# A change to a kernel

A Trainium2 kernel in raw Bass. Each change is traced through the code before it is run; then its result is given, and at the end why.

## The inputs

From the reference program:

~~~python
kernel_name = 'mk_perceiver_d1_seqx_r4_9be328'
~~~

The reference program's inputs, by name, type and shape:

~~~text
x: float32 [16, 64, 256]
ctx_1024: float32 [16, 1601, 256]
L0_xattn_Wq: float32 [256, 256]
L0_xattn_bq: float32 [256]
L0_xattn_Wk: float32 [256, 256]
L0_xattn_bk: float32 [256]
L0_xattn_Wv: float32 [256, 256]
L0_xattn_bv: float32 [256]
L0_xattn_Wo: float32 [256, 256]
L0_xattn_bo: float32 [256]
L0_attn_Wqkv: float32 [256, 768]
L0_attn_bqkv: float32 [768]
L0_attn_Wout: float32 [256, 256]
L0_attn_bout: float32 [256]
L0_ffn_wg: float32 [256, 8]
L0_ffn_W: float32 [8, 256, 256]
L0_ffn_b: float32 [8, 256]
~~~

## The kernel

This version passes the check below. Parts that the changes do not touch are left out, as marked.

~~~python
import numpy as np
import concourse.bass as bass
from concourse import mybir
from contextlib import ExitStack
P = 128
D = 256
KT = D // P
HEADS = 16
DH = D // HEADS
B = 16
SQ = 64
SK = 1601
NCH = -(-SK // P)
SKP = SK + SK % 2
LAST = SK - (NCH - 1) * P
HP = HEADS // 2
TILES = B * SQ // P
E = 8
CAP = B * SQ // E
EPS = 1e-5
VW = 66
OW = 65
NPAR = 4
NSB = 2
QSENT = 16 * 3 * 4
LANES = 2
ROUNDS = TILES // LANES
C_ID, C_TRI, C_MASK, C_J, C_DESC, C_ROPE = 0, 128, 256, 264, 266, 274
NCONST = C_ROPE + 2 * DH
NPIECE = -(-SK // 512)
KUNITS = KT * NPIECE
VUNITS = -(-NCH // 2)
NKV = KUNITS + VUNITS
FULL = SK // 512
MUNITS = 2 * (4 * FULL + 1)
NM = MUNITS + 2
KV_SLOTS = [[0, 1], [2, 3], [8, 9], [4, 5], [6], [10, 7], [], [11], [12], [13], [], [], [14]]
M_COUNT = [0, 0, 0, 3, 1, 2, 2, 4, 4, 3, 2, 2, 3]
M_SLOTS = [list(range(sum(M_COUNT[:k]), sum(M_COUNT[:k + 1]))) for k in range(NCH)]
PE_ORDER, PE_FIRST = '0mKm1mwWKm', 'K0RmmKm1wKWm'
DVE_ORDER, DVE_FIRST = 'mpammKmK', 'KmapmKKmm'
ACT_ORDER, ACT_FIRST = '0K1K', 'KR0K1K'
LOW_AT = [0, 0, 0, 4]
SHIFT_SLOT = 10
SHIFT_POS = [M_SLOTS[SHIFT_SLOT][0], NM - 1]
def max_unit(m):
    half, nth = divmod(m, 4 * FULL + 1)
    if nth < 4 * FULL:
        return [(0, 4 * half + nth // FULL, nth % FULL)]
    rest = SK - FULL * 512
    return [(j * rest, 4 * half + j, FULL) for j in range(4)]
def q_at(hp):
    return 2 * (hp % 4) + hp // 4
def front_pos(m):
    return m + (m >= SHIFT_POS[0])
KV_POS = {u: n for n, u in enumerate(u for slot in KV_SLOTS for u in slot)}
GPS_CHUNKS = [2, 4, 5, 6, 7, 8, 9, 10, 11, 12]
DVE_CHUNKS = [k for k in range(NCH) if k not in GPS_CHUNKS]
LAST_GPS = [0, 3, 6, 9]
LAST_DVE = [k for k in range(NCH) if k not in LAST_GPS]
def piece(n):
    return n * 512, min(512, SK - n * 512)
def keys_of(k):
    return k * P, (P if k < NCH - 1 else LAST)
ONES2 = float(np.array([0x3F803F80], np.uint32).view(np.float32)[0])
class Step:
    def __init__(self, i, u):
        self.i, self.u, self.par = i, u, u % 2
        self.front = i is not None or u < B
        self.attend = i is not None or 1 <= u <= B
        self.tail = i is not None or u >= 2
    def at(self, n, c):
        return n * self.u + c if self.i is None else self.i * (2 * n) + (n * self.u + c)
    def half(self, c):
        return self.u // 2 + c if self.i is None else self.i + (self.u // 2 + c)
def low_chunks(step, back):
    last = step.i is None and step.u - back == B - 1
    return (LAST_GPS, LAST_DVE) if last else (GPS_CHUNKS, DVE_CHUNKS)
def wait(eng, sem, step, n, c):
    if step.i is None and n * step.u + c <= 0:
        return
    assert n * step.u + c > 0
    eng.wait_ge(sem, step.at(n, c))
def run_steps(emit, last):
    for u in range(last):
        emit(Step(None, u))
def last_use(k, slots_now, slots_before):
    for j in range(k - 1, -1, -1):
        if slots_now[j] == slots_now[k]:
            return j
    n = len(slots_before)
    for j in range(n - 1, -1, -1):
        if slots_before[j] == slots_now[k]:
            return j - n
    raise ValueError(k)
S_BANK = [h % NSB for h in range(2 * NCH)]
P_SLOT = [[(k + par) % NPAR for k in range(NCH)] for par in range(2)]
S_PREV = [last_use(h, S_BANK, S_BANK) for h in range(2 * NCH)]
P_PREV = [[last_use(k, P_SLOT[par], P_SLOT[1 - par]) for k in range(NCH)] for par in range(2)]
def build(nc, x, ctxT, wqT, wkT, wvT, bqk, woT, wqkv, wout, brows, wg, weT, be, consts, ones2, out):
    f32, bf16 = mybir.dt.float32, mybir.dt.bfloat16
    ALU, ACT, AX = mybir.AluOpType, mybir.ActivationFunctionType, mybir.AxisListType
    ctx = ExitStack()
    with ctx:
        def sb(name, shape, dt=f32):
            return ctx.enter_context(nc.sbuf_tensor(name, shape, dt))
        def sem(name):
            return ctx.enter_context(nc.semaphore(name))
        cst = sb("cst", [P, NCONST])
        ident, tri = cst[:, C_ID:C_ID + P], cst[:, C_TRI:C_TRI + P]
        mask8, jmask = cst[:, C_MASK:C_MASK + 8], cst[:, C_J:C_J + 2]
# ... lines 112 to 114 left out
        half_neg = sb("half_neg", [P, TILES])
        x_all = sb("x_all", [P, TILES * D])
# ... lines 117 to 121 left out
        kstack = [sb(f"kstack{p}", [P, HP, SKP], bf16) for p in range(2)]
        vstack = [sb(f"vstack{p}", [P, NCH, HP, VW], bf16) for p in range(2)]
        qstack = [sb(f"qstack{p}", [P, HP, P], bf16) for p in range(2)]
        prob = [sb(f"prob{p}", [P, HP * P]) for p in range(NPAR)]
        plow = [sb(f"plow{p}", [P, HP * P], bf16) for p in range(NPAR)]
# ... lines 127 to 133 left out
        w_f = [att_all[:, n * KT * D:(n + 1) * KT * D].rearrange("p (k n) -> p k n", k=KT) for n in range(2)]
        w_hi = [sb(f"w_hi{n}", [P, KT, D], bf16) for n in range(2)]
        w_lo = [sb(f"w_lo{n}", [P, KT, D], bf16) for n in range(2)]
        bcol = sb("bcol", [P, 2, KT])
        bq4 = sb("bq4", [P, KT])
        wq_sb = prob[0][:, 0:KT * D].rearrange("p (k n) -> p k n", k=KT)
        h0 = prob[1][:, :].rearrange("p (t n) -> p t n", n=D)
        h0T = [cbuf[1][:, k, 0:B * SQ] for k in range(KT)]
        qT = [prob[2], prob[3]]
        qhi = [plow[0], plow[1]]
        qlo = [plow[2], plow[3]]
        qbd_hi = kstack[1][:, 0:4, :].rearrange("p a n -> p (a n)")[:, 0:B * 2 * P]\
            .rearrange("p (b t c) -> p b t c", b=B, t=KT)
        qbd_lo = kstack[1][:, 4:8, :].rearrange("p a n -> p (a n)")[:, 0:B * 2 * P]\
            .rearrange("p (b t c) -> p b t c", b=B, t=KT)
        q_dram = nc.dram_tensor("q_stacked", [B, 96, HP, P], bf16, kind="Internal").ap()
        st0 = sb("st0", [P, TILES, 6])
        mv0 = sb("mv0", [P, TILES, 2])
        ve0 = sb("ve0", [P, TILES])
        rs0 = sb("rs0", [P, TILES])
        wo_sb = sb("wo_sb", [P, KT, D])
        wqkv_sb = sb("wqkv_sb", [P, KT, 3 * D])
        wqkv_low = sb("wqkv_low", [P, KT, 3 * D], bf16)
        wout_sb = sb("wout_sb", [P, KT, D])
        wg_sb = sb("wg_sb", [P, KT, E])
        be_sb = sb("be_sb", [E, D])
        brow = sb("brow", [P, 6, D])
# ... lines 161 to 167 left out
        def carve(n):
            r = min(r for r in range(len(rooms)) if used[r] + n <= rooms[r].shape[1])
            used[r] += n
            return rooms[r][:, used[r] - n:used[r]]
# ... lines 172 to 184 left out
        def lane_tiles(name, shape):
            return [sb(f"{name}_{n}", shape) for n in lanes]
# ... lines 187 to 190 left out
        before = lane_tiles("before", [P, E])
# ... lines 192 to 194 left out
        ps_kv = ctx.enter_context(nc.psum_tensor("ps_kv", [P, 2, 512], f32))
        ps_front = ctx.enter_context(nc.psum_tensor("ps_front", [P, 2, 512], f32))
        ps_score = ctx.enter_context(nc.psum_tensor("ps_score", [P, NSB, 512], f32))
        ps_out = ctx.enter_context(nc.psum_tensor("ps_out", [P, 2, 512], f32))
        f_bank = [[pair[:, n, :] for n in range(2)] for pair in (ps_kv, ps_front)]
        b_bank = [[pair[:, n, :] for n in range(2)] for pair in (ps_score, ps_out)]
        ld_ones, qhi_rdy, qbd_hi_rdy = sem("ld_ones"), sem("qhi_rdy"), sem("qbd_hi_rdy")
        ld_x, ld_c, ld_w, ld_wq, ld_b, ld_t, ld_e = (
            sem(n) for n in ("ld_x", "ld_c", "ld_w", "ld_wq", "ld_b", "ld_t", "ld_e"))
        ones_set, chain0, ve0_rdy, rs0_rdy = (sem(n) for n in ("ones_set", "chain0", "ve0_rdy", "rs0_rdy"))
        fills_set = sem("fills_set")
        h0_rdy, h0T_ps, h0T_rdy, q_ps, qbd_lo_rdy, q_sent, w_rdy = (
            sem(n) for n in ("h0_rdy", "h0T_ps", "h0T_rdy", "q_ps", "qbd_lo_rdy", "q_sent", "w_rdy"))
        c_loaded = [sem("c_loaded0"), sem("c_loaded1")]
        q_loaded = sem("q_loaded")
# ... lines 210 to 233 left out
        def added(p, n):
            return p * E + n
        def values(eng, p, back=0):
            due = [p * LANES + (n + 1 - back * LANES) for n in lanes]
            return due if isinstance(p, int) else [eng.snap(value) for value in due]
        def rounds(eng, emit):
            emit(0, values(eng, 0), None)
            with eng.Fori(1, ROUNDS) as p:
                emit(p, values(eng, p), values(eng, p, 1))
            emit(ROUNDS, None, values(eng, ROUNDS, 1))
        block = ctx.enter_context(nc.Block())
        def high(a):
            return a.bitcast(bf16)[:, 1::2]
        def kv_bank(step, u):
            return ps_kv[:, (KV_POS[u] + NKV * step.par) % 2, :]
        def c_high(par, k, n0, n):
            return cbuf[par][:, k, :].bitcast(bf16)[:, 2 * n0 + 1:2 * (n0 + n):2]
        def p_high(slot, c0, n):
            return prob[slot][:, :].bitcast(bf16)[:, 2 * c0 + 1:2 * (c0 + n):2]
        @block.sync
        def _(sp):
            sp.dma_start(x_all[:, :].rearrange("p (t d) -> p t d", t=TILES),
                         x.rearrange("(t p) d -> p t d", p=P)).then_inc(ld_x, 16)
            sp.dma_start(wq_sb, wqT.rearrange("(k p) n -> p k n", p=P)).then_inc(ld_wq, 16)
            sp.dma_start(cbuf[0][:, :, :], ctxT[0].rearrange("(k p) n -> p k n", p=P)).then_inc(c_loaded[0], 16)
            def steps(step):
                par = step.par
                now, nxt = step.at(1, 0), step.at(1, 2)
                wait(sp, score_done, step, 2 * NCH, -2 * NCH)
                src = q_dram[bass.ds(now, 1)] if step.i is not None else q_dram[step.u:step.u + 1]
                sp.dma_start(qstack[par][0:96, :, :], src[0]).then_inc(q_loaded, 16)
                for t in range(KT):
                    wait(sp, kv_free, step, NKV, KV_POS[NPIECE * (t + 1) - 1] + 1)
                    for r in range(4):
                        for g, src in enumerate((khigh, klow, khigh)):
                            sp.dma_start(kstack[par][32 * g:32 * g + 32, 4 * t + r, 0:SK],
                                         src[32 * r:32 * r + 32, t, 0:SK]).then_inc(k_stacked[4 * t + r], 16)
                if step.i is not None or step.u + 2 < B:
                    wait(sp, kv_done, step, NKV, NKV)
                    src = ctxT[nxt] if step.i is None else ctxT[bass.ds(nxt, 1)][0]
                    sp.dma_start(cbuf[par][:, :, :], src.rearrange("(k p) n -> p k n", p=P))\
                        .then_inc(c_loaded[par], 16)
            sp.dma_start(kstack[0][96:98, :, :].rearrange("p a n -> p (a n)").bitcast(f32), ones2).then_inc(ld_ones, 16)
            sp.wait_ge(q_ps, 4)
            sp.dma_start(cbuf[1][:, :, :], ctxT[1].rearrange("(k p) n -> p k n", p=P)).then_inc(c_loaded[1], 16)
            sp.wait_ge(qbd_hi_rdy, 2)
            for g, parts in enumerate((qbd_hi, qbd_hi, qbd_lo)):
                if g == 2:
                    sp.wait_ge(qbd_lo_rdy, 2)
                for r in range(4):
                    sp.dma_start(q_dram[:, 32 * g:32 * g + 32, 2 * r:2 * r + 2, :].rearrange("b q t c -> q b (t c)"),
                                 parts[32 * r:32 * r + 32, :, :, :].rearrange("q b t c -> q b (t c)"))\
                        .then_inc(q_sent, 16)
            sp.wait_ge(q_sent, QSENT)
            sp.dma_start(kstack[1][96:98, :, :].rearrange("p a n -> p (a n)").bitcast(f32), ones2).then_inc(ld_ones, 16)
            run_steps(steps, B)
            sp.wait_ge(kv_done, NKV * B)
            for k in range(KT):
                sp.dma_start(we_sb[k].rearrange("p (e n) -> p e n", e=E),
                             weT.rearrange("e (k p) n -> k p e n", p=P)[k]).then_inc(ev["out"] if k else ld_e, 16)
            with sp.Fori(0, ROUNDS) as p:
                due = values(sp, p)
                for n in lanes:
                    row = sp.snap(p * (LANES * P) + n * P)
                    sp.wait_ge(ev["y"], due[n])
                    sp.wait_ge(ld_x, 16)
                    sp.dma_start(out[bass.ds(row, P), :], b_y[n]).then_inc(ev["out"], 16)
            sp.wait_ge(ev["out"], 16 * TILES + 16)
        @block.gpsimd
        def _(pool):
            nc.gpsimd.memset(ones_f[:, :], 1.0).then_inc(ones_set, 1)
            nc.gpsimd.memset(half_neg[:, :], -0.5).then_inc(ones_set, 1)
            pool.dma_start(cst[:, :], consts).then_inc(ld_c, 16)
            pool.dma_start(w_f[0][:, :, :], wkT.rearrange("(k p) n -> p k n", p=P)).then_inc(ld_w, 16)
            pool.dma_start(w_f[1][:, :, :], wvT.rearrange("(k p) n -> p k n", p=P)).then_inc(ld_w, 16)
            pool.dma_start(bcol[:, :, :], bqk).then_inc(ld_b, 16)
            pool.wait_ge(ones_set, 2)
            pool.wait_ge(ve0_rdy, 1)
            nc.gpsimd.tensor_tensor(rs0[:, :], ve0[:, :], half_neg[:, :], ALU.pow).then_inc(rs0_rdy, 1)
            pool.dma_start(wo_sb[:, :, :], woT.rearrange("(k p) n -> p k n", p=P)).then_inc(ld_t, 16)
            pool.dma_start(wqkv_sb[:, :, :], wqkv.rearrange("(k p) n -> p k n", p=P)).then_inc(ld_t, 16)
            pool.dma_start(wout_sb[:, :, :], wout.rearrange("(k p) n -> p k n", p=P)).then_inc(ld_t, 16)
            pool.dma_start(wg_sb[:, :, :], wg.rearrange("(k p) n -> p k n", p=P)).then_inc(ld_t, 16)
            pool.dma_start(be_sb[:, :], be).then_inc(ld_t, 16)
            pool.dma_start(brow[:, :, :].rearrange("p a n -> p (a n)"), brows.partition_broadcast(P)).then_inc(ld_t, 16)
            def low_context(par, quarter):
                k, (a, n) = quarter // 2, ((0, 801), (801, 800))[quarter % 2]
                nc.gpsimd.tensor_tensor(clow[par][:, k, a:a + n], cbuf[par][:, k, a:a + n], c_high(par, k, a, n),
                                        ALU.subtract).then_inc(clow_done, 1)
            pool.wait_ge(c_loaded[0], 16)
            for quarter in range(4):
                low_context(0, quarter)
            pool.wait_ge(ld_t, 16 * 6)
            for k in range(KT):
                nc.gpsimd.tensor_tensor(wqkv_low[:, k, :], wqkv_sb[:, k, :], high(wqkv_sb[:, k, :]), ALU.subtract)\
                    .then_inc(wqkv_rdy, 1)
            def steps(step):
                par = step.par
                if step.i is not None or step.u + 1 < B:
                    pool.wait_ge(c_loaded[1 - par], ctx_value(step))
                    wait(pool, kv_done, step, NKV, 0)
                    for quarter in range(4):
                        if LOW_AT[quarter] == 0 or not step.attend:
                            low_context(1 - par, quarter)
                if step.attend:
                    b = 1 - par
                    for nth, k in enumerate(low_chunks(step, 1)[0]):
                        if step.i is not None or step.u + 1 < B:
                            for quarter in range(4):
                                if nth and LOW_AT[quarter] == nth:
                                    low_context(1 - par, quarter)
                        _, n = keys_of(k)
                        slot = P_SLOT[b][k]
                        wait(pool, exp_done, step, 2 * NCH, 2 * k + 2 - 2 * NCH)
                        wait(pool, pv_done, step, NCH, P_PREV[b][k] + 1 - NCH)
                        nc.gpsimd.tensor_tensor(plow[slot][0:n, :], prob[slot][0:n, :], p_high(slot, 0, HP * P)[0:n],
                                                ALU.subtract).then_inc(plow_gps, 1)
            def ctx_value(step):
                loads = 16 * ((step.u + 1) // 2 + 1)
                return loads if step.i is None else step.i * 16 + loads
            run_steps(steps, B + 2)
            def inverse_roots(a, due):
                for n in lanes:
                    pool.wait_ge(ev["var" + a], due[n])
                    nc.gpsimd.tensor_tensor(rs[a][n][:, :], ve[a][n][:, :], half_neg[:, 0:1], ALU.pow)\
                        .then_inc(ev["rs" + a], 1)
            def low_rows(a, low, rows, high_rows, due):
                for n in lanes:
                    pool.wait_ge(ev[f"h{a}H"], due[n])
                    nc.gpsimd.tensor_tensor(flat3(low[n]), flat3(rows[n]), flat3(high_rows[n]), ALU.subtract)\
                        .then_inc(ev[f"h{a}L"], 1)
            def emit(p, front, back):
# ... lines 366 to 379 left out
                if front:
# ... lines 381 to 389 left out
                    for n in lanes:
                        pool.wait_ge(ev["x1"], front[n])
                        if back:
                            pool.wait_ge(ev["x2"], back[n])
                        nc.gpsimd.tensor_tensor(b_res[n], f_x[n], brow[:, 5, :], ALU.add).then_inc(ev["res"], 1)
            pool.wait_ge(att_done, 2 * B)
            rounds(pool, emit)
        @block.tensor
        def _(pe):
            pe.wait_ge(ld_c, 16)
            for t in range(TILES):
                pe.wait_ge(h0_rdy, t + 1)
                if t >= 2:
                    pe.wait_ge(h0T_rdy, t - 1)
                for k in range(KT):
                    mm = nc.tensor.transpose(ps_front[:, t % 2, k * P:(k + 1) * P],
                                             h0[:, t % 4, k * P:(k + 1) * P], ident)
                mm.then_inc(h0T_ps, 1)
            pe.wait_ge(ld_wq, 16)
            pe.wait_ge(h0T_rdy, TILES)
            for o in range(KT):
                for half in range(2):
                    for k, hT in enumerate(h0T):
                        mm = nc.tensor.matmul(ps_score[:, half, :] if o == 0 else ps_out[:, half, :],
                                              wq_sb[:, k, o * P:(o + 1) * P], hT[:, half * 512:half * 512 + 512],
                                              start=(k == 0), stop=(k == KT - 1))
                    mm.then_inc(q_ps, 1)
            pe.wait_ge(w_rdy, 4)
            def project(step, u):
                par = step.par
# ... lines 420 to 439 left out
            def max_scores(step, m):
                par = step.par
                ps = ps_front[:, front_pos(m) % 2, :]
                bank_free(step, front_pos(m))
                if m == 0:
                    wait(pe, q_loaded, step, 16, 16)
                for at, hp, n in max_unit(m):
                    n0, nn = piece(n)
                    if n == 0:
# ... lines 449 to 452 left out
            def bank_free(step, pos, back=0):
                pos, back = (pos - 2, back) if pos >= 2 else (pos - 2 + NM, back + 1)
                if pos in SHIFT_POS:
                    wait(pe, shift_copied, step, 2, SHIFT_POS.index(pos) + 1 - 2 * back)
                else:
                    wait(pe, m_free, step, MUNITS, pos - (pos > SHIFT_POS[0]) + 1 - MUNITS * back)
            def shift_rows(step, half, back):
                wait(pe, shift_ready, step, 2, half + 1 - 2 * back)
                bank_free(step, SHIFT_POS[half], back)
                for j in range(4):
                    mm = nc.tensor.matmul(ps_front[96:98, SHIFT_POS[half] % 2, j * P:(j + 1) * P],
                                          mparts[:, 4 * half + j, :], ident_bf[:, :], start=True, stop=True,
                                          tile_position=(0, 96))
                mm.then_inc(shift_done, 1)
# ... lines 467 to 501 left out
            def steps(step):
                def weigh_part(k, half):
                    if k >= 2 and step.attend:
                        weigh(step, k - 2, 1, half)
                    if k < 2 and step.tail:
                        weigh(step, NCH - 2 + k, 2, half)
                for k in range(NCH):
                    ms = list(M_SLOTS[k]) if step.front else []
                    kv = list(KV_SLOTS[k]) if step.front else []
                    if k == 0 and step.front:
                        pe.wait_ge(c_loaded[step.par], step.half(1) * 16)
                        wait(pe, clow_done, step, 4, 4)
                    if k == 0 and step.i is None and step.u == 1:
                        pe.wait_ge(fills_set, 2)
                        pe.wait_ge(ld_ones, 32)
                    if k == SHIFT_SLOT and step.front:
                        shift_rows(step, 0, 0)
                    for what in PE_FIRST if k == 0 else PE_ORDER:
                        if what == "m" and ms:
                            max_scores(step, ms.pop(0))
                        if what == "K" and kv:
                            project(step, kv.pop(0))
                        if what == "R" and step.attend:
                            shift_rows(step, 1, 1)
                        if what in "01" and step.attend:
                            score_half(step, 2 * k + int(what))
                        if what in "wW":
                            weigh_part(k, "wW".index(what))
            run_steps(steps, B + 2)
            def transposes(dst, src, need, done, value):
                pe.wait_ge(ev[need], value)
                for j in range(src.shape[1] // P):
                    mm = nc.tensor.transpose(dst[:, j * P:(j + 1) * P], src[:, j * P:(j + 1) * P], ident)
                mm.then_inc(ev[done], 1)
            def product(dst, lhsT, rhs, done):
                for k in range(KT):
                    mm = nc.tensor.matmul(dst, lhsT[:, k, :], rhs(k), start=(k == 0), stop=(k == KT - 1))
                mm.then_inc(done, 1)
            def product3(dst, rows_high, rows_low, w, w_low, done, low_event, value):
                for k in range(KT):
                    for part, rhs in enumerate((high(w(k)), w_low(k))):
                        nc.tensor.matmul(dst, rows_high[:, k, :], rhs, start=(k == 0 and part == 0), stop=False)
                pe.wait_ge(ev[low_event], value)
                for k in range(KT):
                    mm = nc.tensor.matmul(dst, rows_low[:, k, :], high(w(k)), start=False, stop=(k == KT - 1))
                mm.then_inc(done, 1)
            def experts(n, pair, value):
                if pair == 0:
                    pe.wait_ge(ev["h2H"], value)
                cols = slice(2 * pair * D, 2 * (pair + 1) * D)
                product3(b_bank[n][pair % 2], b_high[n], b_low[n], lambda k: we_sb[k][:, cols],
                         lambda k: we_low[k][:, cols], e_ps[pair], "h2L", value)
# ... lines 554 to 631 left out
            rounds(pe, emit)
        @block.scalar
        def _(act):
            for t in range(TILES):
                act.wait_ge(h0T_ps, t + 1)
                for k, hT in enumerate(h0T):
                    cp = nc.scalar.copy(hT[:, t * P:(t + 1) * P], ps_front[:, t % 2, k * P:(k + 1) * P])
                cp.then_inc(h0T_rdy, 1)
            act.wait_ge(qhi_rdy, 1)
            for o in range(KT):
                for j in range(2):
                    cp = nc.scalar.activation(qbd_hi[:, :, o, j * SQ:(j + 1) * SQ],
                                              qhi[o][:, :].rearrange("p (b q) -> p b q", b=B), ACT.Copy,
                                              scale=jmask[:, j:j + 1])
                cp.then_inc(qbd_hi_rdy, 1)
            def high_part(step, u):
                par = step.par
                wait(act, kv_done, step, NKV, KV_POS[u] + 1)
                if u < KUNITS:
                    t, n = divmod(u, NPIECE)
                    n0, nn = piece(n)
                    if n == 0:
                        for r in range(4):
                            wait(act, k_stacked[4 * t + r], step, 48, 0)
                    nc.scalar.activation(khigh[:, t, n0:n0 + nn], kv_bank(step, u)[:, 0:nn], ACT.Identity,
                                         bias=bcol[:, 1, t:t + 1]).then_inc(high_done, 1)
                else:
                    c0 = 2 * (u - KUNITS)
                    nch = min(2, NCH - c0)
                    rows = P if c0 + nch < NCH else LAST
                    if u == KUNITS:
                        wait(act, pv_done, step, NCH, -NCH)
                    nc.scalar.copy(vstack[par][0:rows, c0:c0 + nch, :, 0:32],
                                   kv_bank(step, u)[0:rows, 0:nch * D].rearrange("p (c h d) -> p c h d", c=nch, h=HP))\
                        .then_inc(high_done, 1)
            def exponentials(step, h):
                k, e = divmod(h, 2)
                b = 1 - step.par
                _, nn = keys_of(k)
                slot = P_SLOT[b][k]
                wait(act, score_done, step, 2 * NCH, h + 1 - 2 * NCH)
                if e == 0:
                    wait(act, pv_done, step, NCH, P_PREV[b][k] + 1 - NCH)
                nc.scalar.activation(prob[slot][0:nn, e * 512:e * 512 + 512], ps_score[0:nn, S_BANK[h], :], ACT.Exp)\
                    .then_inc(exp_done, 1)
            def copy_shift(step, half, back):
                wait(act, shift_done, step, 2, half + 1 - 2 * back)
                nc.scalar.copy(qstack[(step.par + back) % 2][96:98, half::2, :],
                               ps_front[96:98, SHIFT_POS[half] % 2, :].rearrange("p (h c) -> p h c", h=4))\
                    .then_inc(shift_copied, 1)
            def steps(step):
                for k in range(NCH):
                    kv = list(KV_SLOTS[k]) if step.front else []
                    if k == SHIFT_SLOT and step.front:
                        copy_shift(step, 0, 0)
                    if k == 2 and step.tail:
                        wait(act, pv_done, step, NCH, -NCH)
                        nc.scalar.copy(osb2[:, :, :], ps_out[:, :, 0:4 * OW]).then_inc(out_copied, 1)
                    for what in ACT_FIRST if k == 0 else ACT_ORDER:
                        if what == "K" and kv:
                            high_part(step, kv.pop(0))
                        if what == "R" and step.attend:
                            copy_shift(step, 1, 1)
                        if what in "01" and step.attend:
                            exponentials(step, 2 * k + int(what))
            run_steps(steps, B + 2)
            def evacuate(dst, src, need, done, value):
                act.wait_ge(ev[need], value)
                nc.scalar.copy(dst, src).then_inc(ev[done], 1)
            def transposed(rows, src, name, due, high_rows=None):
                for n in lanes:
                    evacuate(flat3(rows[n]), src[n][:, 0:D], name + "T_ps", name + "T", due[n])
                    if high_rows:
                        nc.scalar.copy(flat3(high_rows[n]), src[n][:, 0:D]).then_inc(ev[name + "H"], 1)
            def emit(p, front, back):
                if back:
# ... lines 708 to 728 left out
                for n in lanes if front else ():
                    for g in range(2):
                        act.wait_ge(ev[f"pT_ps{g}"], front[n])
                        cp = nc.scalar.copy(flat3(pT[n])[:, g * 512:(g + 1) * 512], f_bank[n][g])
                    cp.then_inc(ev["pT"], 1)
            rounds(act, emit)
        @block.vector
        def _(dve):
            count = [0]
            def link(ins):
                count[0] += 1
                ins.then_inc(chain0, 1)
                dve.wait_ge(chain0, count[0])
            for p in range(2):
                nc.vector.memset(vstack[p][:, :, :, 64:66], 1.0).then_inc(fills_set, 1)
            dve.wait_ge(ld_x, 16)
            for t in range(TILES):
                st = nc.vector.bn_stats(st0[:, t, :], x_all[:, t * D:(t + 1) * D])
            link(st)
            for t in range(TILES):
                ag = nc.vector.bn_aggr(mv0[:, t, :], st0[:, t, :])
            link(ag)
            nc.vector.tensor_scalar_add(ve0[:, :], mv0[:, :, 1], EPS).then_inc(ve0_rdy, 1)
            dve.wait_ge(ld_b, 16)
            nc.vector.tensor_scalar_mul(bq4[:, :], bcol[:, 0, :], DH ** -0.5)
            dve.wait_ge(ld_c, 16)
            nc.vector.tensor_copy(ident_bf[:, :], ident)
            dve.wait_ge(rs0_rdy, 1)
            for t in range(TILES):
                if t >= 4:
                    dve.wait_ge(h0T_ps, t - 3)
                nc.vector.tensor_scalar(h0[:, t % 4, :], x_all[:, t * D:(t + 1) * D], mv0[:, t, 0:1], rs0[:, t:t + 1],
                                        ALU.subtract, ALU.mult).then_inc(h0_rdy, 1)
            dve.wait_ge(ld_w, 32)
            for n in range(2):
                nc.vector.tensor_copy(w_hi[n][:, :, :], w_f[n][:, :, :]).then_inc(w_rdy, 1)
            dve.wait_ge(w_rdy, 2)
            for n in range(2):
                nc.vector.tensor_tensor(w_lo[n][:, :, :], w_f[n][:, :, :], w_hi[n][:, :, :], ALU.subtract)\
                    .then_inc(w_rdy, 1)
            for o in range(KT):
                for half in range(2):
                    dve.wait_ge(q_ps, 2 * o + half + 1)
                    last = nc.vector.tensor_scalar(
                        qT[o][:, half * 512:half * 512 + 512], ps_score[:, half, :] if o == 0 else ps_out[:, half, :],
                        DH ** -0.5, bq4[:, o:o + 1], ALU.mult, ALU.add)
            link(last)
            for o in range(KT):
                last = nc.vector.tensor_copy(qhi[o][:, :], qT[o][:, :])
            last.then_inc(qhi_rdy, 1)
            dve.wait_ge(qhi_rdy, 1)
            for o in range(KT):
                last = nc.vector.tensor_tensor(qlo[o][:, :], qT[o][:, :], qhi[o][:, :], ALU.subtract)
            link(last)
            for o in range(KT):
                for j in range(2):
                    last = nc.vector.tensor_scalar(qbd_lo[:, :, o, j * SQ:(j + 1) * SQ],
                                                   qlo[o][:, :].rearrange("p (b q) -> p b q", b=B),
                                                   jmask[:, j:j + 1], None, ALU.mult)
                last.then_inc(qbd_lo_rdy, 1)
            nc.vector.memset(before[0][:, :], 0.0).then_inc(ev["before"], 1)
            def low_prob(step, k):
                b = 1 - step.par
                _, nn = keys_of(k)
                slot = P_SLOT[b][k]
                wait(dve, exp_done, step, 2 * NCH, 2 * k + 2 - 2 * NCH)
                wait(dve, pv_done, step, NCH, P_PREV[b][k] + 1 - NCH)
                nc.vector.tensor_tensor(plow[slot][0:nn, :], prob[slot][0:nn, :], p_high(slot, 0, HP * P)[0:nn],
                                        ALU.subtract).then_inc(plow_dve, 1)
            def low_part(step, u):
                par = step.par
# ... lines 800 to 816 left out
            def maximum(step, m):
                wait(dve, m_done, step, MUNITS, m + 1)
                ps = ps_front[:, front_pos(m) % 2, :]
                unit = max_unit(m)
                _, hp, n = unit[0]
                _, nn = piece(n)
                nc.vector.reduce_max(maxes[:, hp:hp + len(unit), n],
                                     ps[:, 0:len(unit) * nn].rearrange("p (h k) -> p h k", k=nn), AX.X).then_inc(m_free, 1)
                if m % (MUNITS // 2) == MUNITS // 2 - 1:
                    shift(step, m // (MUNITS // 2))
# ... lines 827 to 851 left out
            def steps(step):
                for k in range(NCH):
                    ms = list(M_SLOTS[k]) if step.front else []
                    kv = list(KV_SLOTS[k]) if step.front else []
                    for what in DVE_FIRST if k == 0 else DVE_ORDER:
                        if what == "m" and ms:
                            maximum(step, ms.pop(0))
                        if what == "K" and kv:
                            low_part(step, kv.pop(0))
                        if what == "p" and step.attend and k >= 1 and k - 1 in low_chunks(step, 1)[1]:
                            low_prob(step, k - 1)
                        if what == "a" and k == 3 and step.tail:
                            attended(step)
                if step.attend and NCH - 1 in low_chunks(step, 1)[1]:
                    low_prob(step, NCH - 1)
            run_steps(steps, B + 2)
            def tt(out_, a, b, op, done, value, need=()):
                for name in need:
                    dve.wait_ge(ev[name], value)
                nc.vector.tensor_tensor(out_, a, b, op).then_inc(ev[done], 1)
            def moments(n, a, x_rows, value):
                dve.wait_ge(ev["x" + a], value)
                nc.vector.bn_stats(stats[a][n][:, :], x_rows).then_inc(ev["stats" + a], 1)
                dve.wait_ge(ev["stats" + a], value)
                nc.vector.tensor_copy(spare[n][:, :], x_rows[:, 0:1])
                nc.vector.bn_aggr(mv[a][n][:, :], stats[a][n][:, :]).then_inc(ev["agg" + a], 1)
                dve.wait_ge(ev["agg" + a], value)
                nc.vector.tensor_scalar_add(ve[a][n][:, :], mv[a][n][:, 1:2], EPS).then_inc(ev["var" + a], 1)
            def normalised(n, a, x_rows, dst, value):
                dve.wait_ge(ev["rs" + a], value)
                nc.vector.tensor_scalar(dst, x_rows, mv[a][n][:, 0:1], rs[a][n][:, :], ALU.subtract, ALU.mult)\
                    .then_inc(ev["h" + a], 1)
# ... lines 884 to 903 left out
            def count(n, due):
                tt(before[(n + 1) % LANES][:, :], before[n][:, :], mask[n][:, :], ALU.add, "before", due[n],
                   ("mask", "before"))
            def weights(n, due):
                dve.wait_ge(ev["ex"], due)
                nc.vector.reciprocal(gate[n][:, :], lsum[n][:, :]).then_inc(ev["gate"], 1)
                dve.wait_ge(ev["loc_ps"], due)
                nc.vector.scalar_tensor_tensor(keep[n][:, :], locations(n), float(CAP), mask[n][:, :], ALU.is_lt,
                                               ALU.mult).then_inc(ev["keep"], 1)
                dve.wait_ge(ev["keep"], due)
                dve.wait_ge(ev["gate"], due)
                nc.vector.tensor_scalar(wgt[n][:, :], keep[n][:, :], gate[n][:, :], None, ALU.mult).then_inc(ev["wgt"], 1)
# ... lines 916 to 1017 left out
_INS = ["x", "ctxT", "wqT", "wkT", "wvT", "bqk", "woT", "wqkv", "wout", "brows", "wg", "weT", "be", "consts", "ones2"]
# ... lines 1019 to 1032 left out
def kernel(**inputs):
# ... lines 1034 to 1053 left out
    for name in _INS:
        v = _np.ascontiguousarray(arrays[name])
        ins[f"in_{name}"] = v
        args.append(nc.dram_tensor(f"in_{name}", v.shape, _mybir.dt.from_np(v.dtype), kind="ExternalInput").ap())
    args.append(nc.dram_tensor("out_0", (B * SQ, D), _mybir.dt.float32, kind="ExternalOutput").ap())
# ... lines 1059 to 1062 left out
~~~

## The check

Each version is built for the chip and then run in the instruction-level simulator with its race detector on. The run must end, and the outputs must be finite and agree with the reference within bounds. A version can fail by a data race, a semaphore race, a deadlock, NaN or inf, wrong values, a read of memory that it has not written, or a refusal by the build. The simulator fills memory that was never written with NaN and refuses most reads of bytes that still belong to an earlier tile.

## Change 1, to the kernel above

~~~diff
--- before.py
+++ after.py
@@ -23,6 +23,8 @@
 NPAR = 4
 NSB = 2
 QSENT = 16 * 3 * 4
+QFIRST = 16 * 3 * 4
+HALF = TILES // 2
 LANES = 2
 ROUNDS = TILES // LANES
 C_ID, C_TRI, C_MASK, C_J, C_DESC, C_ROPE = 0, 128, 256, 264, 266, 274
@@ -136,12 +138,12 @@
         w_lo = [sb(f"w_lo{n}", [P, KT, D], bf16) for n in range(2)]
         bcol = sb("bcol", [P, 2, KT])
         bq4 = sb("bq4", [P, KT])
+        qscale = sb("qscale", [P, 2])
+        qbias = sb("qbias", [P, 2, KT])
         wq_sb = prob[0][:, 0:KT * D].rearrange("p (k n) -> p k n", k=KT)
         h0 = prob[1][:, :].rearrange("p (t n) -> p t n", n=D)
         h0T = [cbuf[1][:, k, 0:B * SQ] for k in range(KT)]
         qT = [prob[2], prob[3]]
-        qhi = [plow[0], plow[1]]
-        qlo = [plow[2], plow[3]]
         qbd_hi = kstack[1][:, 0:4, :].rearrange("p a n -> p (a n)")[:, 0:B * 2 * P]\
             .rearrange("p (b t c) -> p b t c", b=B, t=KT)
         qbd_lo = kstack[1][:, 4:8, :].rearrange("p a n -> p (a n)")[:, 0:B * 2 * P]\
@@ -149,7 +151,6 @@
         q_dram = nc.dram_tensor("q_stacked", [B, 96, HP, P], bf16, kind="Internal").ap()
         st0 = sb("st0", [P, TILES, 6])
         mv0 = sb("mv0", [P, TILES, 2])
-        ve0 = sb("ve0", [P, TILES])
         rs0 = sb("rs0", [P, TILES])
         wo_sb = sb("wo_sb", [P, KT, D])
         wqkv_sb = sb("wqkv_sb", [P, KT, 3 * D])
@@ -198,10 +199,10 @@
         ps_out = ctx.enter_context(nc.psum_tensor("ps_out", [P, 2, 512], f32))
         f_bank = [[pair[:, n, :] for n in range(2)] for pair in (ps_kv, ps_front)]
         b_bank = [[pair[:, n, :] for n in range(2)] for pair in (ps_score, ps_out)]
-        ld_ones, qhi_rdy, qbd_hi_rdy = sem("ld_ones"), sem("qhi_rdy"), sem("qbd_hi_rdy")
-        ld_x, ld_c, ld_w, ld_wq, ld_b, ld_t, ld_e = (
-            sem(n) for n in ("ld_x", "ld_c", "ld_w", "ld_wq", "ld_b", "ld_t", "ld_e"))
-        ones_set, chain0, ve0_rdy, rs0_rdy = (sem(n) for n in ("ones_set", "chain0", "ve0_rdy", "rs0_rdy"))
+        ld_ones, qconst_rdy, qT_rdy, qbd_hi_rdy = (sem(n) for n in ("ld_ones", "qconst_rdy", "qT_rdy", "qbd_hi_rdy"))
+        ld_x, ld_x2, ld_c, ld_w, ld_wq, ld_b, ld_t, ld_e = (
+            sem(n) for n in ("ld_x", "ld_x2", "ld_c", "ld_w", "ld_wq", "ld_b", "ld_t", "ld_e"))
+        ones_set, chain0 = sem("ones_set"), sem("chain0")
         fills_set = sem("fills_set")
         h0_rdy, h0T_ps, h0T_rdy, q_ps, qbd_lo_rdy, q_sent, w_rdy = (
             sem(n) for n in ("h0_rdy", "h0T_ps", "h0T_rdy", "q_ps", "qbd_lo_rdy", "q_sent", "w_rdy"))
@@ -252,16 +253,20 @@
             return prob[slot][:, :].bitcast(bf16)[:, 2 * c0 + 1:2 * (c0 + n):2]
         @block.sync
         def _(sp):
-            sp.dma_start(x_all[:, :].rearrange("p (t d) -> p t d", t=TILES),
-                         x.rearrange("(t p) d -> p t d", p=P)).then_inc(ld_x, 16)
+            sp.dma_start(x_all[:, 0:HALF * D].rearrange("p (t d) -> p t d", t=HALF),
+                         x.rearrange("(t p) d -> p t d", p=P)[:, 0:HALF, :]).then_inc(ld_x, 16)
             sp.dma_start(wq_sb, wqT.rearrange("(k p) n -> p k n", p=P)).then_inc(ld_wq, 16)
             sp.dma_start(cbuf[0][:, :, :], ctxT[0].rearrange("(k p) n -> p k n", p=P)).then_inc(c_loaded[0], 16)
             def steps(step):
                 par = step.par
-                now, nxt = step.at(1, 0), step.at(1, 2)
+                nxt = step.at(1, 2)
                 wait(sp, score_done, step, 2 * NCH, -2 * NCH)
-                src = q_dram[bass.ds(now, 1)] if step.i is not None else q_dram[step.u:step.u + 1]
-                sp.dma_start(qstack[par][0:96, :, :], src[0]).then_inc(q_loaded, 16)
+                if step.u == 1:
+                    sp.wait_ge(q_sent, QSENT)
+                    sp.dma_start(kstack[1][96:98, :, :].rearrange("p a n -> p (a n)").bitcast(f32), ones2)\
+                        .then_inc(ld_ones, 16)
+                if step.u:
+                    sp.dma_start(qstack[par][0:96, :, :], q_dram[step.u]).then_inc(q_loaded, 16)
                 for t in range(KT):
                     wait(sp, kv_free, step, NKV, KV_POS[NPIECE * (t + 1) - 1] + 1)
                     for r in range(4):
@@ -276,16 +281,11 @@
             sp.dma_start(kstack[0][96:98, :, :].rearrange("p a n -> p (a n)").bitcast(f32), ones2).then_inc(ld_ones, 16)
             sp.wait_ge(q_ps, 4)
             sp.dma_start(cbuf[1][:, :, :], ctxT[1].rearrange("(k p) n -> p k n", p=P)).then_inc(c_loaded[1], 16)
-            sp.wait_ge(qbd_hi_rdy, 2)
             for g, parts in enumerate((qbd_hi, qbd_hi, qbd_lo)):
-                if g == 2:
-                    sp.wait_ge(qbd_lo_rdy, 2)
+                sp.wait_ge(qbd_lo_rdy if g == 2 else qbd_hi_rdy, KT)
                 for r in range(4):
-                    sp.dma_start(q_dram[:, 32 * g:32 * g + 32, 2 * r:2 * r + 2, :].rearrange("b q t c -> q b (t c)"),
-                                 parts[32 * r:32 * r + 32, :, :, :].rearrange("q b t c -> q b (t c)"))\
-                        .then_inc(q_sent, 16)
-            sp.wait_ge(q_sent, QSENT)
-            sp.dma_start(kstack[1][96:98, :, :].rearrange("p a n -> p (a n)").bitcast(f32), ones2).then_inc(ld_ones, 16)
+                    sp.dma_start(qstack[0][32 * g:32 * g + 32, 2 * r:2 * r + 2, :], parts[32 * r:32 * r + 32, 0, :, :])\
+                        .then_inc(q_loaded, 16)
             run_steps(steps, B)
             sp.wait_ge(kv_done, NKV * B)
             for k in range(KT):
@@ -297,25 +297,14 @@
                     row = sp.snap(p * (LANES * P) + n * P)
                     sp.wait_ge(ev["y"], due[n])
                     sp.wait_ge(ld_x, 16)
+                    sp.wait_ge(ld_x2, 16)
                     sp.dma_start(out[bass.ds(row, P), :], b_y[n]).then_inc(ev["out"], 16)
             sp.wait_ge(ev["out"], 16 * TILES + 16)
         @block.gpsimd
         def _(pool):
             nc.gpsimd.memset(ones_f[:, :], 1.0).then_inc(ones_set, 1)
             nc.gpsimd.memset(half_neg[:, :], -0.5).then_inc(ones_set, 1)
-            pool.dma_start(cst[:, :], consts).then_inc(ld_c, 16)
-            pool.dma_start(w_f[0][:, :, :], wkT.rearrange("(k p) n -> p k n", p=P)).then_inc(ld_w, 16)
-            pool.dma_start(w_f[1][:, :, :], wvT.rearrange("(k p) n -> p k n", p=P)).then_inc(ld_w, 16)
-            pool.dma_start(bcol[:, :, :], bqk).then_inc(ld_b, 16)
-            pool.wait_ge(ones_set, 2)
-            pool.wait_ge(ve0_rdy, 1)
-            nc.gpsimd.tensor_tensor(rs0[:, :], ve0[:, :], half_neg[:, :], ALU.pow).then_inc(rs0_rdy, 1)
-            pool.dma_start(wo_sb[:, :, :], woT.rearrange("(k p) n -> p k n", p=P)).then_inc(ld_t, 16)
-            pool.dma_start(wqkv_sb[:, :, :], wqkv.rearrange("(k p) n -> p k n", p=P)).then_inc(ld_t, 16)
-            pool.dma_start(wout_sb[:, :, :], wout.rearrange("(k p) n -> p k n", p=P)).then_inc(ld_t, 16)
-            pool.dma_start(wg_sb[:, :, :], wg.rearrange("(k p) n -> p k n", p=P)).then_inc(ld_t, 16)
-            pool.dma_start(be_sb[:, :], be).then_inc(ld_t, 16)
-            pool.dma_start(brow[:, :, :].rearrange("p a n -> p (a n)"), brows.partition_broadcast(P)).then_inc(ld_t, 16)
+            pool.wait_ge(h0_rdy, TILES)
             def low_context(par, quarter):
                 k, (a, n) = quarter // 2, ((0, 801), (801, 800))[quarter % 2]
                 nc.gpsimd.tensor_tensor(clow[par][:, k, a:a + n], cbuf[par][:, k, a:a + n], c_high(par, k, a, n),
@@ -323,6 +312,12 @@
             pool.wait_ge(c_loaded[0], 16)
             for quarter in range(4):
                 low_context(0, quarter)
+            pool.dma_start(wo_sb[:, :, :], woT.rearrange("(k p) n -> p k n", p=P)).then_inc(ld_t, 16)
+            pool.dma_start(wqkv_sb[:, :, :], wqkv.rearrange("(k p) n -> p k n", p=P)).then_inc(ld_t, 16)
+            pool.dma_start(wout_sb[:, :, :], wout.rearrange("(k p) n -> p k n", p=P)).then_inc(ld_t, 16)
+            pool.dma_start(wg_sb[:, :, :], wg.rearrange("(k p) n -> p k n", p=P)).then_inc(ld_t, 16)
+            pool.dma_start(be_sb[:, :], be).then_inc(ld_t, 16)
+            pool.dma_start(brow[:, :, :].rearrange("p a n -> p (a n)"), brows.partition_broadcast(P)).then_inc(ld_t, 16)
             pool.wait_ge(ld_t, 16 * 6)
             for k in range(KT):
                 nc.gpsimd.tensor_tensor(wqkv_low[:, k, :], wqkv_sb[:, k, :], high(wqkv_sb[:, k, :]), ALU.subtract)\
@@ -406,9 +401,9 @@
                                              h0[:, t % 4, k * P:(k + 1) * P], ident)
                 mm.then_inc(h0T_ps, 1)
             pe.wait_ge(ld_wq, 16)
-            pe.wait_ge(h0T_rdy, TILES)
-            for o in range(KT):
-                for half in range(2):
+            for half in range(2):
+                pe.wait_ge(h0T_rdy, HALF * (half + 1))
+                for o in range(KT):
                     for k, hT in enumerate(h0T):
                         mm = nc.tensor.matmul(ps_score[:, half, :] if o == 0 else ps_out[:, half, :],
                                               wq_sb[:, k, o * P:(o + 1) * P], hT[:, half * 512:half * 512 + 512],
@@ -442,7 +437,7 @@
                 ps = ps_front[:, front_pos(m) % 2, :]
                 bank_free(step, front_pos(m))
                 if m == 0:
-                    wait(pe, q_loaded, step, 16, 16)
+                    wait(pe, q_loaded, step, 16, QFIRST)
                 for at, hp, n in max_unit(m):
                     n0, nn = piece(n)
                     if n == 0:
@@ -632,18 +627,36 @@
             rounds(pe, emit)
         @block.scalar
         def _(act):
+            act.dma_start(cst[:, :], consts).then_inc(ld_c, 16)
+            act.dma_start(x_all[:, HALF * D:TILES * D].rearrange("p (t d) -> p t d", t=HALF),
+                          x.rearrange("(t p) d -> p t d", p=P)[:, HALF:TILES, :]).then_inc(ld_x2, 16)
+            act.dma_start(bcol[:, :, :], bqk).then_inc(ld_b, 16)
+            act.dma_start(w_f[0][:, :, :], wkT.rearrange("(k p) n -> p k n", p=P)).then_inc(ld_w, 16)
+            act.dma_start(w_f[1][:, :, :], wvT.rearrange("(k p) n -> p k n", p=P)).then_inc(ld_w, 16)
             for t in range(TILES):
                 act.wait_ge(h0T_ps, t + 1)
                 for k, hT in enumerate(h0T):
                     cp = nc.scalar.copy(hT[:, t * P:(t + 1) * P], ps_front[:, t % 2, k * P:(k + 1) * P])
                 cp.then_inc(h0T_rdy, 1)
-            act.wait_ge(qhi_rdy, 1)
-            for o in range(KT):
-                for j in range(2):
-                    cp = nc.scalar.activation(qbd_hi[:, :, o, j * SQ:(j + 1) * SQ],
-                                              qhi[o][:, :].rearrange("p (b q) -> p b q", b=B), ACT.Copy,
-                                              scale=jmask[:, j:j + 1])
-                cp.then_inc(qbd_hi_rdy, 1)
+            act.wait_ge(ld_w, 32)
+            for n in range(2):
+                nc.scalar.copy(w_hi[n][:, :, :], w_f[n][:, :, :]).then_inc(w_rdy, 1)
+            act.wait_ge(qconst_rdy, 3)
+            for half in range(2):
+                for o in range(KT):
+                    act.wait_ge(q_ps, KT * half + o + 1)
+                    for j in range(2):
+                        cp = nc.scalar.activation(
+                            qbd_hi[:, half * HALF * 2:(half + 1) * HALF * 2, o, j * SQ:(j + 1) * SQ],
+                            (ps_score if o == 0 else ps_out)[:, half, :].rearrange("p (b q) -> p b q", q=SQ),
+                            ACT.Identity, scale=qscale[:, j:j + 1], bias=qbias[:, j, o:o + 1])
+                    cp.then_inc(qbd_hi_rdy, 1)
+            def send_q(n):
+                g, r = divmod(n, 4)
+                parts = qbd_lo if g == 2 else qbd_hi
+                act.wait_ge(qbd_lo_rdy if g == 2 else qbd_hi_rdy, 2 * KT)
+                act.dma_start(q_dram[:, 32 * g:32 * g + 32, 2 * r:2 * r + 2, :].rearrange("b q t c -> q b (t c)"),
+                              parts[32 * r:32 * r + 32, :, :, :].rearrange("q b t c -> q b (t c)")).then_inc(q_sent, 16)
             def high_part(step, u):
                 par = step.par
                 wait(act, kv_done, step, NKV, KV_POS[u] + 1)
@@ -687,6 +700,8 @@
                     if k == 2 and step.tail:
                         wait(act, pv_done, step, NCH, -NCH)
                         nc.scalar.copy(osb2[:, :, :], ps_out[:, :, 0:4 * OW]).then_inc(out_copied, 1)
+                    if step.u == 0 and k:
+                        send_q(k - 1)
                     for what in ACT_FIRST if k == 0 else ACT_ORDER:
                         if what == "K" and kv:
                             high_part(step, kv.pop(0))
@@ -741,51 +756,48 @@
                 dve.wait_ge(chain0, count[0])
             for p in range(2):
                 nc.vector.memset(vstack[p][:, :, :, 64:66], 1.0).then_inc(fills_set, 1)
-            dve.wait_ge(ld_x, 16)
-            for t in range(TILES):
-                st = nc.vector.bn_stats(st0[:, t, :], x_all[:, t * D:(t + 1) * D])
-            link(st)
-            for t in range(TILES):
-                ag = nc.vector.bn_aggr(mv0[:, t, :], st0[:, t, :])
-            link(ag)
-            nc.vector.tensor_scalar_add(ve0[:, :], mv0[:, :, 1], EPS).then_inc(ve0_rdy, 1)
             dve.wait_ge(ld_b, 16)
-            nc.vector.tensor_scalar_mul(bq4[:, :], bcol[:, 0, :], DH ** -0.5)
+            nc.vector.tensor_scalar_mul(bq4[:, :], bcol[:, 0, :], DH ** -0.5).then_inc(qconst_rdy, 1)
             dve.wait_ge(ld_c, 16)
             nc.vector.tensor_copy(ident_bf[:, :], ident)
-            dve.wait_ge(rs0_rdy, 1)
-            for t in range(TILES):
-                if t >= 4:
-                    dve.wait_ge(h0T_ps, t - 3)
-                nc.vector.tensor_scalar(h0[:, t % 4, :], x_all[:, t * D:(t + 1) * D], mv0[:, t, 0:1], rs0[:, t:t + 1],
-                                        ALU.subtract, ALU.mult).then_inc(h0_rdy, 1)
-            dve.wait_ge(ld_w, 32)
-            for n in range(2):
-                nc.vector.tensor_copy(w_hi[n][:, :, :], w_f[n][:, :, :]).then_inc(w_rdy, 1)
+            nc.vector.tensor_scalar_mul(qscale[:, :], jmask, DH ** -0.5).then_inc(qconst_rdy, 1)
+            dve.wait_ge(qconst_rdy, 2)
+            nc.vector.tensor_tensor(qbias[:, :, :], bq4[:, :].unsqueeze(1).to_broadcast([P, 2, KT]),
+                                    jmask.unsqueeze(2).to_broadcast([P, 2, KT]), ALU.mult).then_inc(qconst_rdy, 1)
+            for half, loaded in enumerate((ld_x, ld_x2)):
+                tiles = range(HALF * half, HALF * half + HALF)
+                dve.wait_ge(loaded, 16)
+                for t in tiles:
+                    st = nc.vector.bn_stats(st0[:, t, :], x_all[:, t * D:(t + 1) * D])
+                link(st)
+                for t in tiles:
+                    ag = nc.vector.bn_aggr(mv0[:, t, :], st0[:, t, :])
+                link(ag)
+                cols = slice(HALF * half, HALF * half + HALF)
+                link(nc.vector.tensor_scalar(rs0[:, cols], mv0[:, cols, 1], EPS, -0.5, ALU.add, ALU.mult))
+                for t in tiles:
+                    if t >= 4:
+                        dve.wait_ge(h0T_ps, t - 3)
+                    nc.vector.tensor_scalar(h0[:, t % 4, :], x_all[:, t * D:(t + 1) * D], mv0[:, t, 0:1],
+                                            rs0[:, t:t + 1], ALU.subtract, ALU.mult).then_inc(h0_rdy, 1)
             dve.wait_ge(w_rdy, 2)
             for n in range(2):
                 nc.vector.tensor_tensor(w_lo[n][:, :, :], w_f[n][:, :, :], w_hi[n][:, :, :], ALU.subtract)\
                     .then_inc(w_rdy, 1)
-            for o in range(KT):
-                for half in range(2):
-                    dve.wait_ge(q_ps, 2 * o + half + 1)
-                    last = nc.vector.tensor_scalar(
-                        qT[o][:, half * 512:half * 512 + 512], ps_score[:, half, :] if o == 0 else ps_out[:, half, :],
-                        DH ** -0.5, bq4[:, o:o + 1], ALU.mult, ALU.add)
-            link(last)
-            for o in range(KT):
-                last = nc.vector.tensor_copy(qhi[o][:, :], qT[o][:, :])
-            last.then_inc(qhi_rdy, 1)
-            dve.wait_ge(qhi_rdy, 1)
-            for o in range(KT):
-                last = nc.vector.tensor_tensor(qlo[o][:, :], qT[o][:, :], qhi[o][:, :], ALU.subtract)
-            link(last)
-            for o in range(KT):
-                for j in range(2):
-                    last = nc.vector.tensor_scalar(qbd_lo[:, :, o, j * SQ:(j + 1) * SQ],
-                                                   qlo[o][:, :].rearrange("p (b q) -> p b q", b=B),
-                                                   jmask[:, j:j + 1], None, ALU.mult)
-                last.then_inc(qbd_lo_rdy, 1)
+            for half in range(2):
+                cols = slice(half * 512, half * 512 + 512)
+                for o in range(KT):
+                    dve.wait_ge(q_ps, KT * half + o + 1)
+                    nc.vector.tensor_scalar(qT[o][:, cols], (ps_score if o == 0 else ps_out)[:, half, :], DH ** -0.5,
+                                            bq4[:, o:o + 1], ALU.mult, ALU.add).then_inc(qT_rdy, 1)
+                for o in range(KT):
+                    dve.wait_ge(qT_rdy, KT * half + o + 1)
+                    dve.wait_ge(qbd_hi_rdy, KT * half + o + 1)
+                    for j in range(2):
+                        part = (slice(None), slice(half * HALF * 2, (half + 1) * HALF * 2), o, slice(j * SQ, (j + 1) * SQ))
+                        low = nc.vector.scalar_tensor_tensor(qbd_lo[part], qT[o][:, cols].rearrange("p (b q) -> p b q", q=SQ),
+                                                             jmask[:, j:j + 1], qbd_hi[part], ALU.mult, ALU.subtract)
+                    low.then_inc(qbd_lo_rdy, 1)
             nc.vector.memset(before[0][:, :], 0.0).then_inc(ev["before"], 1)
             def low_prob(step, k):
                 b = 1 - step.par
~~~

### Trace

1. Hunks in the diff's order.
- Constants: `QFIRST` = 192, `HALF` = 4.
- Tiles: adds `qscale` [128,2] and `qbias` [128,2,2]; drops `qhi`, `qlo`, `ve0`.
- Semaphores: adds `qconst_rdy`, `qT_rdy`, `ld_x2`; drops `qhi_rdy`, `ve0_rdy`, `rs0_rdy`.
- Sync: x tiles 0..3 only. Batch 0's queries go straight from `kstack[1]` to `qstack[0]` in 12 DMAs. The `q_sent` wait and the `kstack[1]` ones row move into step 1.
- Pool: early loads and the `pow` are gone. A wait on `h0_rdy` is added, and the `ld_t` loads move after `low_context`.
- PE: query projection runs half outside, o inside; `max_scores` waits with offset `QFIRST`.
- Scalar: issues constant, x, bias and weight loads; makes `w_hi` and `qbd_hi`; sends `q_dram` through `send_q`.
- Vector: statistics by halves, `rs0` computed here, new `qbias`, `qT`, `qbd_lo` code.

2. x loads. Sync fills `x_all` columns 0..1023 (`ld_x`), Scalar fills 1024..2047 (`ld_x2`). Vector waits for `loaded` at 16 before each half. The output loop waits on both. Pool's later work follows `h0_rdy` >= 8, which needs both halves. Closed.

3. Statistics, half 0: `bn_stats` for t = 0..3, `link(st)`, `bn_aggr`, `link(ag)`, then `rs0[:, cols]`, linked too. Each dependent read has a wait on `chain0`, as the Trainium skill's Vector page requires for a same-engine read after write. The order is sound. What value is written? The old pair was `tensor_scalar_add(ve0, mv0 var, EPS)` and `tensor_tensor(rs0, ve0, half_neg, ALU.pow)`: (var + eps)^(-0.5). The new line is `tensor_scalar(rs0[:, cols], mv0[:, cols, 1], EPS, -0.5, ALU.add, ALU.mult)`: (var + eps) * (-0.5). For var = 1 the old value is 1.0 and the new one is -0.5; for var = 4, 0.5 against -2.0. Both halves use it.

4. Does a later line repair this? `h0` is (x - mean) * `rs0`; PE transposes it, `wq_sb` multiplies it, and `qT` is the product times `DH ** -0.5` plus `bq4`. `qscale` is jmask times 0.25 and carries no root. The query part without bias is scaled by -0.5*(var+eps)^1.5 with the sign reversed. Softmax does not undo a scale or a sign. The values stay finite.

5. `h0` ring: t = 4 waits `h0T_ps` >= 1, t = 7 waits 4, so slot t%4 was transposed first. PE waits `h0_rdy` t+1; Scalar drains `ps_front`. Closed.

6. Query projection. PE waits `h0T_rdy` >= 4 then 8; 512 columns are four tiles. `q_ps` is 1 for (half 0, o 0), 2 for (0,1), 3 for (1,0), 4 for (1,1). Both readers wait for `KT * half + o + 1`, giving the same numbers. Closed for data.

7. Do Scalar and Vector read one bank together? `qbd_hi`'s activation and `qT`'s `tensor_scalar` both wait on the same `q_ps` value and read the same half of `ps_score` or `ps_out`. Nothing orders them until Vector's `qbd_hi_rdy` wait, which comes after the `qT` instructions. The Trainium skill's PSUM page counts read against read in one bank and quadrant as a collision on the chip. The two accesses are both reads, so no bytes are changed by either; whether the simulator reports the pair is not shown. This stays a possible fault, dependent on timing.

8. Constants: `bq4`, then `qscale`, then a wait for `qconst_rdy` >= 2, then `qbias`; Scalar waits for 3. Vector waited for `ld_b` and `ld_c`, so `bcol` and `cst` are loaded before Scalar's bias reads. `qbias[:, j, o]` = bq4[o]*jmask[j]; the high part is round((ps*0.25 + bq4)*mask). The low part is `qT`*jmask - `qbd_hi`, after `qT_rdy` and `qbd_hi_rdy`. Batch slices are 0..7 and 8..15, eight batches of 64 = 512 columns. Operands are one PSUM input and [P,1] scalars. Closed.

9. Weights: `ld_w` 32, Scalar writes `w_hi` (`w_rdy` 1, 2), Vector waits for 2 and raises it to 4; PE waits for 4. No cycle, as Scalar issues its own loads first.

10. Batch 0. Sync waits `qbd_hi_rdy` >= 2, meaning half 0, both o; batch 0 lies there. The low part is the same. 12 * 16 = 192 = `QFIRST`; step 1 needs 208, step 15 needs 432 = 192 + 15*16. Could step 1's DMA help meet the wait for 192? It follows `q_sent` = 192, which needs `send_q(11)` at k = 12 on Scalar. That comes after `copy_shift` at k = 10, needing `shift_done` from PE, which passed the 192 wait at k = 3. Closed.

11. `kstack[1]` reuse: the step 1 writes follow `q_sent` >= 192, covering the DRAM sends. The batch 0 copies out of `kstack[1]` finished before PE passed 192, by the chain in step 10. `send_q` runs n = 0..11 for k = 1..12 and waits for `qbd_hi_rdy` >= 4 (n = 0..7) or `qbd_lo_rdy` >= 4 (n = 8..11), both reached before Vector's steps. PE's `ld_ones` wait at 32 is met by Sync in step 1, whose waits need only step 0 work. No cycle is visible.

12. Pool: the wait for `ones_set` is gone. `half_neg` is next read in `inverse_roots`, with the same partitions per core. That lies after `att_done`, which depends on later Pool increments such as `clow_done`. Each core reads its own partitions, written long before. The `h0_rdy` wait depends on nothing of Pool now. The `ld_t` wait still stands before `wqkv_low`. Closed on the printed lines.

13. Space: 24 bytes are added and 32 dropped per partition. Left-out bodies (`score_half`, `low_part`, `shift`, `attended`) are not judged.

14. Weighing. The certain fault is `ALU.mult` where the inverse root needs a power: every batch's queries are wrong on every schedule, and attention, then the routing fed by it, moves with them. The same-bank pair of reads in step 7 is only possible. Synchronisation otherwise closes, so the run should end with finite, wrong outputs.

Verdict before the run: it gives wrong values (chance of passing: 3 in 100).

### Result

The version failed with a data race.

~~~text
PsumBankConflict: PSUM bank conflict (core 0): Activation READ(ps_score) and the earlier DVE READ(ps_score) both use PSUM bank 4, partitions 0-31, and nothing orders them: the earlier instruction is DVE instruction #35 and engine Activation is only synchronized with DVE instructions through #32.
Prior Instruction I-12977 : DVE TensorScalarPtr wait:S[q_ps]>=1 out=[dt.float32@prob2_set:[[1024, 128], [1, 512]]] in=[dt.float32@ps_score_set:[[1024, 128], [1, 512]], 0.25, dt.float32@bq4_set:[[2, 128], [1, 1]]] op0=AluOpType.mult reverse0=False op1=AluOpType.add reverse1=False apply_transpose=False is_tensor_scalar_addr=False is_scalar_tensor_tensor=False is_tensor_tensor_scan=False negate_second_output=False  update:S[qT_rdy]++1
Current Instruction I-11032 : ACT Activation wait:S[q_ps]>=1 out=[dt.bfloat16@kstack1_set:[[12816, 128], [256, 8], [1, 64]]] in=[dt.float32@ps_score_set:[[1024, 128], [1, 512]], dt.float32@qbias_set:[[4, 128], [1, 1]], dt.float32@qscale_set:[[2, 128], [1, 1]], 0] func=ActivationFunctionType.Identity 
~~~

## Trying a fix

Step 7 found this pair: Activation's `qbd_hi` read and DVE instruction #35's `qT` read of `ps_score`, bank 4, both after `q_ps` >= 1. Scalar must follow `qT_rdy`, already raised per bank. Step 3's `ALU.mult` also needs mending, since it would give wrong values next.

~~~diff
--- before.py
+++ after.py
@@ -646,4 +646,5 @@
                 for o in range(KT):
                     act.wait_ge(q_ps, KT * half + o + 1)
+                    act.wait_ge(qT_rdy, KT * half + o + 1)
                     for j in range(2):
                         cp = nc.scalar.activation(
@@ -775,5 +776,5 @@
                 link(ag)
                 cols = slice(HALF * half, HALF * half + HALF)
-                link(nc.vector.tensor_scalar(rs0[:, cols], mv0[:, cols, 1], EPS, -0.5, ALU.add, ALU.mult))
+                link(nc.vector.tensor_scalar(rs0[:, cols], mv0[:, cols, 1], EPS, -0.5, ALU.add, ALU.pow))
                 for t in tiles:
                     if t >= 4:
~~~

Each `qT_rdy` increment completes Vector's read of one bank, in the order in which Scalar visits the banks, so all four pairs are ordered. Vector raises both counts of a half before it waits for `qbd_hi_rdy`, so no cycle forms. `ALU.pow` restores (var + eps)^(-0.5). The risks are that the build refuses a power in Vector's `tensor_scalar`, or that a later race was hidden by the early stop. Both look smaller than the chance of passing. Chance of passing: 85 in 100.

The patched version was refused by the build.

~~~text
DOES NOT COMPILE: (TensorScalarPtr: I-12950)Source Kernel "kernel:"File "kernel.py",line 778 [INTERNAL_ERROR] [NCC_IXCG864] ISA check failed
 6# 0x000055CB5D56859B in bin/walrus_driver
[cut]
~~~

### A second try, on top of the first

The build stopped before any run, so the first try's `qT_rdy` wait is untested; its other line fell short. Counting from the hunk head, where `dve.wait_ge(chain0, count[0])` is new line 756, puts the `rs0` line at 777, and the wait added above it moves it to 778, the line named. So TensorScalarPtr I-12950 is Vector's `tensor_scalar` with `ALU.add` and `ALU.pow`, which fails the ISA check. The message does not tell whether the power or the pair is refused. The unchanged kernel took its root with Pool's `tensor_tensor` and `half_neg`, which builds. The repair gives Pool that one operation per half, in place on `rs0`. Vector's third and sixth `link` raise `chain0` to 3 and 6 for Pool; Pool raises `ones_set` to 3 and 4 for Vector. No new tile or semaphore is needed.

~~~diff
--- before.py
+++ after.py
@@ -305,4 +305,9 @@
             nc.gpsimd.memset(ones_f[:, :], 1.0).then_inc(ones_set, 1)
             nc.gpsimd.memset(half_neg[:, :], -0.5).then_inc(ones_set, 1)
+            pool.wait_ge(ones_set, 2)
+            for half in range(2):
+                cols = slice(HALF * half, HALF * half + HALF)
+                pool.wait_ge(chain0, 3 * half + 3)
+                nc.gpsimd.tensor_tensor(rs0[:, cols], rs0[:, cols], half_neg[:, 0:HALF], ALU.pow).then_inc(ones_set, 1)
             pool.wait_ge(h0_rdy, TILES)
             def low_context(par, quarter):
@@ -776,5 +781,6 @@
                 link(ag)
                 cols = slice(HALF * half, HALF * half + HALF)
-                link(nc.vector.tensor_scalar(rs0[:, cols], mv0[:, cols, 1], EPS, -0.5, ALU.add, ALU.pow))
+                link(nc.vector.tensor_scalar_add(rs0[:, cols], mv0[:, cols, 1], EPS))
+                dve.wait_ge(ones_set, 3 + half)
                 for t in tiles:
                     if t >= 4:
~~~

Vector makes var + eps, Pool raises it to -0.5, and Vector waits for that before `h0`, so the values return to the old ones. Pool's roots stand before its `h0_rdy` wait, and half 0 of Vector needs nothing later from Pool, so no cycle forms. Later increments of `chain0` and `ones_set` follow the counted ones. The risk left is a race never reached yet, or a left-out use of `ones_set`; both seem small. Chance of passing: 86 in 100.

The patched version passed the check.

The last run confirms that the ordered reads, Pool's roots and the two reused semaphores pass together; no hunk was tested alone, and it was not run on a chip. The patch cures the race, giving up overlap of the two reads of a bank and the root on Vector alone. "Scalar must follow `qT_rdy`" is too strong: the order could run the other way, with Vector's `qT` read of a bank waiting for Scalar's `qbd_hi_rdy` of that bank. That no other use of `chain0` or `ones_set` disturbs the counts rested partly on left-out lines; the printed lines show none.

## Why change 1 failed

The deciding rule is in the message and on the Trainium skill's PSUM page: two engines may not use one bank and quadrant at once, reads against reads included. Before the change Vector alone read the projection's banks; Scalar took `qhi` from SBUF after `qhi_rdy`.

The second fault is one of value: an inverse root needs a power, and `ALU.mult` by -0.5 is none. The build refused `ALU.add` with `ALU.pow` in Vector's `tensor_scalar`, so the power went back to Pool's `tensor_tensor`, as before the change.

A chip is exposed too: overlapping ScalarE and VectorE reads there raised `PSUM_COLLISION` (status 1004), and mostly returned wrong data.

The trace in hindsight. Step 7 found the exact pair and the missing order, then discounted it: "both reads, so no bytes are changed by either", "a possible fault, dependent on timing". The page it cited says that colliding reads mostly get wrong data. The detector judges order rather than overlap, and two equal `q_ps` waits with no wait between the engines leave the pair unordered on every schedule. Step 14 then ranked it below the value fault, although the pair is met during the query projection, long before any output is compared. Its forecast that the run should end with finite, wrong outputs was therefore false: the detector stopped the run. Step 6's "Closed for data" is correct, but covers only PE before its readers. Step 8's line on the operands does not fit the `qbd_lo` instruction, which reads two SBUF tensors, `qT[o]` and `qbd_hi`, and nothing from PSUM; both start at partition 0, so no fault follows from it.

The second fault, in steps 3 and 4, is real by the code: the line gives -0.5(var + eps). No run shows its effect on the outputs, because the race stopped the check first and both tries replaced the line. The patched version does not have it.

To carry over. When a change gives a PSUM bank a second reader on another engine, look for a wait that orders the two readers, directly or through another engine. A shared wait on the producer orders neither, and in one bank and quadrant an unordered pair of reads is already a fault, met before any wrong value is compared.
